# A change to a kernel

A Trainium2 kernel in raw Bass. Each change is traced through the code before it is run; then its result is given, and at the end why.

## The inputs

From the reference program:

~~~python
kernel_name = 'mk_gnn_resnorm_d2_gnn_r32_2d070c'
~~~

The reference program's inputs, by name, type and shape:

~~~text
x: float32 [3125, 64]
src: int32 [53125]
dst: int32 [53125]
edge_attr_3: float32 [53125, 3]
edge_attr_64: float32 [53125, 64]
L0_gnn_W: float32 [8, 64, 64]
L0_gnn_root: float32 [64, 64]
L0_gnn_gamma: float32 [64]
L0_gnn_beta: float32 [64]
L1_gnn_W1: float32 [64, 128]
L1_gnn_b1: float32 [128]
L1_gnn_W2: float32 [128, 64]
L1_gnn_b2: float32 [64]
L1_gnn_bn_gamma: float32 [64]
L1_gnn_bn_beta: float32 [64]
~~~

## The kernel

This version passes the check below. Parts that the changes do not touch are left out, as marked.

~~~python
import math
from contextlib import ExitStack
import concourse.bass as bass
from concourse import mybir
F32 = mybir.dt.float32
I32 = mybir.dt.int32
I16 = mybir.dt.int16
U8 = mybir.dt.uint8
F8 = mybir.dt.float8e4
BF16 = mybir.dt.bfloat16
ALU = mybir.AluOpType
ACT = mybir.ActivationFunctionType
AX = mybir.AxisListType
def gnn_two_layers(nc, x, src, dst, ea3, ea64, wk_d, root_d, gamma0, beta0,
                   w1_d, b1_d, w2_d, b2_d, gamma1, beta1, out):
    P = 128
    N, C = x.shape
    E = src.shape[0]
    NK = wk_d.shape[0]
    HID = w1_d.shape[1]
    D = ea3.shape[1]
    SLOTS = 4
# ... lines 23 to 29 stand in the diff
    WIN = 12
    KIN = NK + 1
    ZW = KIN * WIN
    RW = CH * WIN
    NR = -(-(N + WIN) // RW)
    NPAD = NR * RW
    PN = 125
    EVEN = PN // 16 * 16
    NT = N // PN
# ... lines 39 to 49 left out
    GROUP = 2
    GWIN = 20
    PAIRS = NT * GWIN
    G = T // GROUP
    GPC = CH // GROUP
    NA = -(-(N + GWIN) // 4) * 4
    MB = 2
# ... lines 57 to 59 left out
    NAB = -(-N // AB)
    SPLIT = 3
    OVER_AT = 3
    WARM = 12
    TPP = 2 * TPA
# ... lines 65 to 70 stand in the diff
    SHARES = {t: range(NT * (t - 1) // 6, NT * t // 6) for t in range(1, 7)}
    PIECES = (range(0, 7), range(7, 13), range(13, 19), range(19, NT))
    HIGH_BITS = -0x0F0F0F10
    COUNT_SCALE = 512.0
    NOWHERE = -8192.0
    MAGIC = 12582912.0
    EPS = 1e-5
    assert N == PN * NT and NB <= 4 and BLK == 4 and D == 3 and NK == 8 and NAB == 7 and NB * TPP >= NT > (NB - 1) * TPP
    assert NCH // STEP == NT + 1 and GPC == 4
    assert all(N - (T - (FINAL - 2 * (NB - 1 - b)) * CH) * (WIN - 1) >= b * TPB * PN for b in range(1, NB))
    assert N - (T - FINAL * CH) * (WIN - 1) >= NE and 0 < NT - EARLY <= TPB
    assert NCH % SLOTS == 0 and TAKE_TO <= NCH - SLOTS and TAKE_TO * CH * P <= E
    assert 0 <= LASTROWS < TB and P == 2 * C and HID == P and FULL == T - 1 and GPC % MB == 0
    ctx = ExitStack()
    with ctx:
        def sb(name, shape, dt=F32):
            return ctx.enter_context(nc.sbuf_tensor(name, shape, dt))
# ... lines 88 to 94 stand in the diff
        comb = sb("comb", [P, T + STEP * CH])
        srcp = sb("srcp", [P, T + STEP * CH])
        missed_row = sb("missed_row", [P, 1])
        missed_any = sb("missed_any", [1, 2], I32)
        base_f = sb("base_f", [1, T + 1])
        base = sb("base", [1, T], I32)
        turn = sb("turn", [1, G], I32)
        basis = sb("basis", [P, T + STEP * CH, KIN])
# ... lines 103 to 138 left out
        u = sb("u", [P, N])
        hid = rows[:, :, :, :].rearrange("p s t c -> p (s t c)")[:, 0:N]
        xroot = u[0:PN, 0:NT * C].rearrange("p (t c) -> p t c", c=C)
        xt = sb("xt", [C, PN])
        codes = [u[:, N - (2 - b) * (HOTS // 4):N - (1 - b) * (HOTS // 4)].bitcast(U8) for b in range(2)]
        hots = [u[0:PN, N - (2 - b) * (HOTS // 4):N - (1 - b) * (HOTS // 4)].bitcast(F8) for b in range(2)]
        made = z_sb[0:TAKES, :, :, :, :].rearrange("p b t k w -> p (b t k w)")
        src_taken = made[:, HOTS // 4:HOTS // 4 + P].bitcast(I32)
        made = made[:, 0:HOTS // 4].bitcast(U8)
        above = whot[0:TAKES, :, :, :].rearrange("p s t w -> p (s t w)")[:, 0:HOTS // 2].bitcast(I16)
        tile_starts = sb("tile_starts", [P, NT])
# ... lines 150 to 156 stand in the diff
        zero = sb("zero", [P, 1])
        ident = sb("ident", [P, P])
        ones = sb("ones", [P, P])
        iota_i = pair[:, 0, 0:2, :].rearrange("p t w -> p (t w)").bitcast(I32)
        iota_h = sb("iota_h", [P, PAIRS], I16)
        wk = sb("wk", [C, NK, C])
# ... lines 163 to 186 left out
        ln_sum = sb("ln_sum", [PN, NT])
        ln_sq_sum = sb("ln_sq_sum", [PN, NT])
# ... lines 189 to 192 left out
        over_row = sb("over_row", [PN, 1])
        fb_idx = sb("fb_idx", [P, 1], I32)
        fb_rel = sb("fb_rel", [P, 2])
        fb_hot = sb("fb_hot", [P, RW])
# ... lines 197 to 203 left out
        ps = ctx.enter_context(nc.psum_tensor("ps", [P, 8, 512], F32))
        z_ps, t_ps, m_ps = ps[:, 0:2, :], ps[:, 2:4, :], ps[:, 4:4 + MB, :]
# ... lines 206 to 217 left out
        codes_loaded = [sem("codes_loaded0"), sem("codes_loaded1")]
        hots_ready, taken, taken_kept = sem("hots_ready"), sem("taken"), sem("taken_kept")
# ... lines 220 to 227 left out
        rel_ready, beyond_ready = sem("rel_ready"), sem("beyond_ready")
        base_spread, missed_ready, missed_summed, flag_ready = (
            sem("base_spread"), sem("missed_ready"), sem("missed_summed"), sem("flag_ready"))
        over_ready, over_summed, over_flag_ready = sem("over_ready"), sem("over_summed"), sem("over_flag_ready")
        xt_turned, xt_ready, xroot_done, xroot_ready = (
            sem("xt_turned"), sem("xt_ready"), sem("xroot_done"), sem("xroot_ready"))
        idx_ready, idx_loaded = sem("idx_ready"), sem("idx_loaded")
# ... lines 235 to 239 left out
        whot_used = sem("whot_used")
        z_done, zsb_ready = sem("z_done"), sem("zsb_ready")
        t_ready, added = sem("t_ready"), sem("added")
# ... lines 243 to 286 left out
        dve_step = sem("dve_step")
        zero_ready, agg_cleared = sem("zero_ready"), sem("agg_cleared")
# ... lines 289 to 326 left out
        def _(sp):
# ... lines 328 to 340 left out
            for at in (slice(0, EVEN), slice(EVEN, PN)):
                sp.dma_start(x_raw[at], node_major(x)[at]).then_inc(x_loaded, 16)
# ... lines 343 to 350 left out
            def load_ea(c, s):
                sp.wait_ge(z_done, c * 2 + 2)
                sp.dma_start(rows[:, s, :, C:P], ea64_full[:, bass.ds(c * CH, CH), :]).then_inc(ea_loaded[s], 16)
            def load_x(n):
                sp.wait_ge(xt_turned, n)
                sp.sem_inc(begun, 1)
                sp.dma_start(x_now[:, :], x[bass.ds(n * PN, PN), :]).then_inc(x_copied, 16)
            def load_codes(c, par):
                sp.dma_start(codes[par], codes_dram[bass.ds(c - TAKE_FROM, 1), :].to_broadcast([P, HOTS])
# ... lines 360 to 366 stand in the diff
                c = i * SLOTS + s
                load_ea(c, s)
                if s % STEP == 0:
                    load_x(i * (SLOTS // STEP) + (s // STEP - 1))
                if taken_too:
                    sp.wait_ge(taken, c - TAKE_FROM)
                    sp.sem_inc(begun, 1)
                    load_codes(c, s % 2)
            with sp.Fori(1, TAKE_TO // SLOTS) as i:
# ... lines 376 to 385 left out
            sp.wait_ge(added, reached(1) * CH + 2 * CH)
            load_counts(0, 1)
            for s in range(SLOTS - 1):
                load_chunk(NCH // SLOTS - 1, s, taken_too=False)
                if s == 1:
                    sp.wait_ge(added, reached(2) * CH + 2 * CH)
                    load_counts(0, 2)
            sp.wait_ge(taken, TAKES + 1)
            sp.wait_ge(taken_kept, TAKES)
            for at in (slice(0, EVEN), slice(EVEN, PN)):
                sp.dma_start(x_nm[at], node_major(x)[at]).then_inc(late_loaded, 16)
# ... lines 397 to 402 left out
            sp.wait_ge(z_done, NCH * 2)
# ... lines 404 to 407 left out
            sp.wait_ge(added, reached(3) * CH + 2 * CH)
            load_counts(0, 3)
            sp.wait_ge(flag_ready, 1)
            flag = sp.value_load(missed_any[0:1, 0:1], min_val=0, max_val=1 << 30)
            with sp.If(flag > 0):
                sp.wait_ge(agg_done, 1)
                with sp.Fori(0, FULL) as t:
                    sp.wait_ge(fb_added[0], t * NR + 1)
                    sp.dma_start(rows[:, 0, 0, C:P], ea64[bass.ds(t * P, P), :]).then_inc(fb_ea, 16)
# ... lines 417 to 421 left out
            for b in range(NB):
# ... lines 423 to 425 left out
                for at in (slice(0, EVEN), slice(EVEN, PN)):
                    sp.dma_start(tiles_of(node_major(out)[at], 1, b), tiles_of(res[at], 1, b)).then_inc(out_stored, 16)
            sp.wait_ge(out_stored, 32 * NB)
        @block.gpsimd
        def _(pool):
            nc.gpsimd.memset(ident[:, :], 0.0).then_inc(pool_step, 1)
            nc.gpsimd.iota(own_i[:, :], pattern=[[0, 1]], base=-PN, channel_multiplier=1).then_inc(iota_ready, 1)
            nc.gpsimd.iota(iota_i[:, :], pattern=[[1, PAIRS]], base=0, channel_multiplier=0).then_inc(iota_ready, 1)
# ... lines 434 to 462 stand in the diff
                    pool.wait_ge(fb_added[layer], t * NR + 1)
                    pool.sem_inc(begun, 1)
                    pool.indirect_dma_start(
                        rows[:, 0, 0, 0:C], None, of,
                        bass.IndirectOffsetOnAxis(ap=fb_idx[:, 0:1], axis=0)).then_inc(fb_fetched[layer], 16)
            pool.wait_ge(flag_ready, 1)
            flag = pool.value_load(missed_any[0:1, 0:1], min_val=0, max_val=1 << 30)
# ... lines 470 to 478 left out
        def _(pe):
# ... lines 480 to 512 left out
            def carry_over(c, g, par):
                t = g * GROUP + GROUP - 1
                at = pe.value_load(bass.AP(turn, offset=c * GPC + g, ap=[[G, 1], [1, 1]]))
# ... lines 516 to 534 left out
            def take_rows(c, par, t):
                if t == min(SHARES):
                    pe.wait_ge(hots_ready, c - (TAKE_FROM - 1))
                    if not isinstance(c, int) or c > TAKE_FROM:
                        pe.wait_ge(taken_kept, c - TAKE_FROM)
# ... lines 540 to 550 left out
            pe.wait_ge(t_ready, 2)
            count_pairs(0, 0, 0)
            count_pairs(0, 0, 1).then_inc(m_ready, 1)
            def chunk(i, s, first=False, turns=True, one_taken=True, takes_next=True):
                c, par = i * SLOTS + s, s % 2
                prev, two = 1 - par, i * (SLOTS // STEP) + s // STEP
                for t in range(CH):
# ... lines 558 to 570 left out
                    if t % (CH // 2) == 0:
                        pe.wait_ge(gathered[s][half], second_half(i, c, s) if half else i * GATHERED + GATHERED)
                        pe.wait_ge(zsb_ready, c * 2 + (half + 1))
                    if one_taken and t == TAKEN:
                        pe.wait_ge(taken_kept, c - (TAKE_FROM - 1))
                    at = (t % (CH // 2)) * ZW
# ... lines 577 to 580 left out
                    if t == CH // 2 - 1 and not first:
                        pe.wait_ge(zsb_ready, c * 2 + 2)
                        if par == 0:
                            pe.wait_ge(xroot_ready, two + 1)
# ... lines 585 to 590 left out
                pe.wait_ge(added, c * CH + CH)
                count_edges(par, whot[:, par, :, :]).then_inc(whot_used, 1)
# ... lines 593 to 597 left out
            def fold_early(e, b):
# ... lines 599 to 602 left out
                if e == 0:
                    pe.wait_ge(added, reached(b) * CH + 2 * CH)
# ... lines 605 to 622 left out
            def last_chunk(i, s):
                c, half_of = i * SLOTS + s, CH // 2
                z_of, hot_of = z_sb[:, 1, :, :, :], whot[:, 1, :, :]
                def products(ts, bank):
                    for t in range(ts.start, ts.stop):
                        at = (t - ts.start) * ZW
# ... lines 629 to 631 left out
                pe.wait_ge(zsb_ready, c * 2 + 2)
# ... lines 633 to 646 left out
                pe.wait_ge(added, c * CH + CH)
                count_edges(1, hot_of, half)
                pe.wait_ge(zsb_ready, c * 2 + 3)
                sum_ea(1, z_of, half)
                through_kernels(1, z_of, t_ready, half)
                pe.wait_ge(adj_kept, KEPT + G)
                for n in range(2):
# ... lines 654 to 657 left out
                    else:
                        pe.wait_ge(gathered[s][1], second_half(i, c - SLOTS, s) + STEP * 16)
                    products(ts, 1 - n)
                    pe.wait_ge(zsb_ready, c * 2 + (4 + n))
                    sum_ea(2 + n, z_of, ts)
# ... lines 663 to 682 stand in the diff
            sum_early(0)
            last_chunk(NCH // SLOTS - 1, SLOTS - 1)
            pe.wait_ge(flag_ready, 1)
            flag = pe.value_load(missed_any[0:1, 0:1], min_val=0, max_val=1 << 30)
            with pe.If(flag > 0):
                pe.wait_ge(agg_done, 1)
                with pe.Fori(0, T) as t:
                    with pe.Fori(0, NR) as r:
# ... lines 691 to 714 left out
            pe.wait_ge(added, T + 2 * CH)
            pe.wait_ge(adj_kept, KEPT + G)
# ... lines 717 to 812 left out
        def _(act):
            with nc.allow_non_contiguous_dma(reason="the first chunk's list of indices"):
                act.dma_start(idx[:, 0:CH], src[0:CH * P].rearrange("(t p) -> p t", p=P)).then_inc(idx_loaded, 16)
            act.dma_start(src_taken, src[TAKE_FROM * CH * P:TAKE_TO * CH * P].rearrange(
                "(c t e) -> c t e", t=CH, e=P)[:, TAKEN, :]).then_inc(src_taken_loaded, 16)
            act.wait_ge(zero_ready, 1)
            nc.scalar.copy(agg[:, :, :].rearrange("p a n -> p (a n)"), zero[:, :].to_broadcast([P, 2 * NPAD])
                           ).then_inc(agg_cleared, 1)
            def lay_out(first, to, n=IDXS):
                nc.scalar.copy(bass.AP(idx, offset=to, ap=[[AHEAD * CH, P], [1, n]]),
                               src_col[:, bass.ds(first, n)]).then_inc(idx_ready, 1)
# ... lines 824 to 829 left out
            act.wait_ge(zero_ready, 4)
# ... lines 831 to 835 left out
            nc.scalar.activation(made, above, ACT.Relu, scale=-1.0, bias=top[0:TAKES, 0:1]).then_inc(prepared, 1)
# ... lines 837 to 846 left out
            def make_hots(i, par, piece):
                if piece == 0:
                    act.wait_ge(codes_loaded[par], i * 16 + 16 * par)
                js = PIECES[piece]
                of = codes[par][:, js.start * P:js.stop * P]
                last = nc.scalar.activation(of, of, ACT.Abs_reciprocal_sqrt, bias=own[:, 0:1], scale=SHARP)
                if piece == len(PIECES) - 1:
                    last.then_inc(hots_ready, 1)
            def keep_xroot(i):
                act.wait_ge(xroot_done, i + 1)
                nc.scalar.copy(xroot[:, bass.ds(i, 1), :].rearrange("p t c -> p (t c)"), xroot_ps
                               ).then_inc(xroot_ready, 1)
# ... lines 859 to 865 left out
            def keep_z(c, par, half):
                if half == 0:
                    act.wait_ge(t_ready, c + 1)
                act.wait_ge(z_done, c * 2 + (2 * SLOTS + half + 1))
                n = CH // 2
                nc.scalar.copy(z_sb[:, par, half * n:(half + 1) * n, :, :],
                               z_ps[:, half, 0:n * ZW].rearrange("p (w k n) -> p w k n", w=n, k=KIN)
                               ).then_inc(zsb_ready, 1)
            def square_early(e, b):
                act.wait_ge(early_centred[e], NB - 1)
# ... lines 876 to 882 stand in the diff
                        keep_pairs(c, g)
                        if g == 1 and par in takes:
                            make_hots(i, par, 0)
                            make_hots(i, par, 1)
                        if g == 0 and not (first and par == 0):
                            keep_z(i * STEP + (par - 1), 1 - par, 1)
                        elif g == 1 and final and par == 1:
                            for b in range(1, NB - 1):
# ... lines 891 to 918 stand in the diff
                first = CH // 2 + n * STEP
                nc.scalar.copy(z_sb[:, 1, first:first + STEP, :, :],
                               z_ps[:, 1 - n, 0:STEP * ZW].rearrange("p (w k n) -> p w k n", w=STEP, k=KIN)
                               ).then_inc(zsb_ready, 1)
            act.wait_ge(eps_ready, 1)
            nc.scalar.activation(unused[:, :], eps[0:PN, :], ACT.Sqrt)
            def copy_fb_idx(layer):
                with act.Fori(0, T) as t:
                    act.wait_ge(fb_added[layer], t * NR + 1)
                    nc.scalar.copy(fb_idx[:, 0:1], src_col[:, bass.ds(t, 1)]).then_inc(fb_idx_ready[layer], 1)
# ... lines 929 to 938 left out
            act.wait_ge(flag_ready, 1)
# ... lines 940 to 1026 left out
        def _(dve):
            steps = [0]
            def then_wait(instruction):
                steps[0] += 1
                instruction.then_inc(dve_step, 1)
                dve.wait_ge(dve_step, steps[0])
            nc.vector.memset(zero[:, :], 0.0).then_inc(zero_ready, 1)
# ... lines 1034 to 1036 left out
            nc.vector.memset(ones[:, :], 1.0).then_inc(ones_ready, 1)
            nc.vector.memset(eps[:, :], EPS).then_inc(eps_ready, 1)
            nc.vector.memset(base_f[0:1, T:T + 1], float(N))
            nc.vector.memset(fb_rel[:, :], 0.0).then_inc(z_done, 2 * SLOTS)
            nc.vector.memset(unused[:, :], 0.0).then_inc(taken, 1)
            nc.vector.memset(top[:, :], PN + 1.0).then_inc(zero_ready, 1)
            dve.wait_ge(iota_ready, 2)
# ... lines 1044 to 1049 stand in the diff
            dve.wait_ge(dst_loaded, 48)
# ... lines 1051 to 1068 stand in the diff
            nc.vector.scalar_tensor_tensor(out=srcp[:, 0:T], in0=srcj[:, :], scalar=-float(PN), in1=srcf[:, :],
                                           op0=ALU.mult, op1=ALU.add)
            dve.wait_ge(ends_ready, BASE_F)
            dve.wait_ge(ends_ready, DST_COL)
            dve.wait_ge(base_spread, 1)
            nc.vector.tensor_tensor(rel[:, 0:T], dst_col[:, :], ps[:, 6, 0:T], ALU.subtract).then_inc(rel_ready, 1)
            then_wait(nc.vector.tensor_tensor(
                in_group.rearrange("p (g n) -> p g n", n=GROUP), dst_col[:, :].rearrange("p (g n) -> p g n", n=GROUP),
                ps[:, 6, 0:T].rearrange("p (g n) -> p g n", n=GROUP)[:, :, 0:1].to_broadcast([P, G, GROUP]),
                ALU.subtract))
            nc.vector.scalar_tensor_tensor(out=comb[:, 0:T], in0=srcj[:, :], scalar=float(GWIN),
                                           in1=in_group[:, :], op0=ALU.mult, op1=ALU.add)
            nc.vector.tensor_tensor(beyond[:, :], dst_col[:, :], ps[:, 4, 0:T], ALU.is_gt).then_inc(beyond_ready, 1)
            then_wait(nc.vector.tensor_tensor(group_steps[0:1, 0:G], base_f[0:1, GROUP:T + 1:GROUP], base_f[0:1, 0:T:GROUP],
                                              ALU.subtract))
            then_wait(nc.vector.tensor_scalar(turn[0:1, :], group_steps[0:1, 0:G], 0.0, float(GWIN - 1), ALU.max, ALU.min))
# ... lines 1085 to 1090 left out
            then_wait(nc.vector.tensor_scalar(w_lohi[:, :, :, 0], w_lohi[:, :, :, 1], -1.0, 1.0, ALU.mult, ALU.add))
            for hi in range(2):
                last = nc.vector.tensor_tensor(w_pair[:, :, 2 * hi:2 * hi + 2], w_lohi[:, 0, :, :],
                                               w_lohi[:, 1, :, hi:hi + 1].to_broadcast([P, T, 2]), ALU.mult)
            then_wait(last)
            for hi in range(2):
# ... lines 1097 to 1103 stand in the diff
                dve.wait_ge(whot_ready, c)
                nc.vector.tensor_tensor(hot[:, :, :], iota_p.rearrange("p (a w) -> p a w", a=1).to_broadcast([P, CH, WIN]), each(rel[:, bass.ds(c * CH, CH)], WIN), ALU.is_equal
                                        ).then_inc(hot_ready, 1)
            def build_weights(c, par):
                dve.wait_ge(whot_used, c)
                dve.wait_ge(hot_ready, c + 1)
                nc.vector.tensor_tensor(
                    whot[:, par, :, :].rearrange("p t (k w) -> p t k w", k=KIN),
                    hot[:, :, :].rearrange("p t (a w) -> p t a w", a=1).to_broadcast([P, CH, KIN, WIN]),
                    basis[:, bass.ds(c * CH, CH), :].rearrange("p t (k a) -> p t k a", a=1
                                                               ).to_broadcast([P, CH, KIN, WIN]),
                    ALU.mult).then_inc(whot_ready, 1)
# ... lines 1116 to 1124 left out
            def starts_of(c, ts):
                return [dve.value_load(bass.AP(base, offset=c * CH + t, ap=[[T, 1], [1, 1]])) for t in ts]
            def add_window(c, par, start, t):
                view = bass.AP(agg, offset=start, ap=[[2 * NPAD, P], [NPAD, 2], [1, WIN]])
                dve.wait_ge(added, c * CH + (t + 2 * CH))
                nc.vector.tensor_tensor(
                    view, view, sum_banks[:, par, 0:2 * RW].rearrange("p (a w) -> p a w", a=2)[:, :, t * WIN:(t + 1) * WIN],
                    ALU.add).then_inc(added, 1)
            def add_windows(c, par, at, ts=range(CH), later=0):
# ... lines 1134 to 1146 stand in the diff
            for c in range(STEP):
                for half in range(2):
                    build_pairs(c, c, half)
                    for t in range(half * CH // 2, (half + 1) * CH // 2):
# ... lines 1151 to 1172 stand in the diff
            nc.vector.scalar_tensor_tensor(out=x_rest, in0=x_raw, scalar=COUNT_SCALE, in1=xs_part(0), op0=ALU.mult,
                                           op1=ALU.subtract).then_inc(xs_left, 1)
            def keep_taken(i, par):
                c, slot = i * STEP + (par + 1), ((i + par) & 1) * 2 + (1 - par)
                dve.wait_ge(taken, c - (TAKE_FROM - 2))
                nc.vector.tensor_reduce(
                    bass.AP(rows, offset=slot * (CH * P) + TAKEN * P, ap=[[SLOTS * CH * P, P], [1, C]]),
                    taken_ps.rearrange("p (n c) -> p c n", n=PARTS), AX.X, ALU.add).then_inc(taken_kept, 1)
            def two_chunks(i, first=False, takes=True):
                for par in range(STEP):
                    c, after, before = i * STEP + par, i * STEP + (par + STEP), i * STEP + (par - 1)
                    adds = not (first and par == 0)
                    if adds:
                        at = starts_of(before, range(0, 2))
                    dve.wait_ge(m_ready, c * GPC + (GPC // 2 + 1))
                    build_pairs(after, par, 0)
                    if adds:
                        at += starts_of(before, range(2, 4))
                        dve.wait_ge(t_ready, before + 3)
                    for t in range(CH // 2):
                        if adds:
                            add_window(before, 1 - par, at[t], t)
                        build_node(after, par, t)
                    place_edges(after)
                    if adds:
                        at += starts_of(before, range(4, 5))
                    dve.wait_ge(m_ready, c * GPC + (GPC + 1))
                    if takes:
                        keep_taken(i, par)
                    build_pairs(after, par, 1)
                    if adds:
                        at += starts_of(before, range(5, 7))
                    for t in range(CH // 2, CH):
                        if adds:
                            add_window(before, 1 - par, at[t], t)
                        build_node(after, par, t)
# ... lines 1209 to 1219 stand in the diff
            def per_node(v, layer, b):
                return nodes_of(v, layer, b).rearrange("p (t a) -> p t a", a=1).to_broadcast(
                    [PN, len(bank_tiles(layer, b)), C])
            def begin_early(e, b):
                dve.wait_ge(early_folded[e], b)
# ... lines 1225 to 1229 left out
                nc.vector.tensor_tensor(tiles_of(h_early, 0, b),
                                        ps[0:PN, 7, 0:TPB * C].rearrange("p (t c) -> p t c", c=C),
                                        per_node(inv_cnt, 0, b), ALU.mult).then_inc(early_step[e], 1)
                dve.wait_ge(early_step[e], 4 * b - 1)
                dve.wait_ge(xroot_ready, bank_tiles(0, b)[-1] + 2)
# ... lines 1235 to 1237 left out
                nc.vector.tensor_reduce(early_sums[:, b - 1, :], tiles_of(h_early, 0, b).rearrange("p t c -> p c t"),
                                        AX.X, ALU.add).then_inc(early_summed[e], 1)
            def centre_early(e):
                dve.wait_ge(mean_ready[e], 1)
                for b in range(1, NB):
                    nc.vector.scalar_tensor_tensor(out=tiles_of(h_early, 0, b), in0=spread(ps[0:PN, 7, 0:C], 0, b),
                                                   scalar=-1.0 / NE, in1=tiles_of(h_early, 0, b), op0=ALU.mult,
                                                   op1=ALU.add).then_inc(early_centred[e], 1)
            def sum_early_squares(e, b):
# ... lines 1247 to 1254 stand in the diff
                two_chunks(i, takes=False)
                for b in range(1, NB):
                    if (i + 1) * STEP == reached(b) + 3:
                        begin_early(0, b)
            add_windows(NCH - 3, 1, places[0])
# ... lines 1260 to 1262 left out
            at, ends_at = places[1], places[2]
            dve.wait_ge(flag_ready, 1)
# ... lines 1265 to 1270 left out
            dve.wait_ge(added, T + 2 * CH)
            dve.sem_inc(agg_done, 1)
            def all_ranges(t, layer, into, of):
                nc.vector.tensor_copy(fb_rel[:, 0:1], dst_col[:, bass.ds(t, 1)]).then_inc(fb_step[layer], 1)
                with dve.Fori(0, NR) as r:
# ... lines 1276 to 1294 left out
                    nc.vector.tensor_tensor(view, view, of, ALU.add).then_inc(fb_added[layer], 1)
# ... lines 1296 to 1309 left out
            def sum_late(of, n, done):
                nc.vector.tensor_reduce(bank_sums[:, n, :], tiles_of(of, 0, 0).rearrange("p t c -> p c t"),
                                        AX.X, ALU.add).then_inc(done, 1)
            def scale_all(b):
                nc.vector.tensor_tensor(tiles_of(h, 0, b), tiles_of(h if b == 0 else h_early, 0, b),
                                        spread(scale[:, :], 0, b), ALU.mult).then_inc(scaled, 1)
            def shift_all(b, shift):
                dve.wait_ge(scaled, b + 1)
                nc.vector.tensor_tensor(tiles_of(h, 0, b), tiles_of(h, 0, b), spread(shift, 0, b),
                                        ALU.add).then_inc(y_ready, 1)
            def sum_nodes(b):
                nc.vector.tensor_reduce(nodes_of(ln_sum, 0, b), tiles_of(h, 0, b), AX.X, ALU.add).then_inc(ln_summed, 1)
# ... lines 1322 to 1330 left out
            def scale_nodes(layer, b, to, ready):
# ... lines 1332 to 1334 left out
                nc.vector.tensor_tensor(tiles_of(to, layer, b), tiles_of(h, layer, b), per_node(ln_rstd, layer, b),
                                        ALU.mult).then_inc(ready, 1)
            late = bank_tiles(0, 0)
            dve.wait_ge(xroot_ready, NT + 1)
            then_wait(nc.vector.scalar_tensor_tensor(out=tiles_of(h, 0, 0), in0=spread(ps[0:PN, 7, 0:C], 0, 0),
                                                     scalar=-1.0 / NE, in1=tiles_of(xroot, 0, 0), op0=ALU.mult, op1=ALU.add))
            dve.wait_ge(counted, 1)
            then_wait(nc.vector.tensor_scalar(nodes_of(inv_cnt, 0, 0), ps[0:PN, 4, len(late) * C:len(late) * (C + 1)],
                                              1.0, None, ALU.max))
            then_wait(nc.vector.reciprocal(nodes_of(inv_cnt, 0, 0), nodes_of(inv_cnt, 0, 0)))
            dve.wait_ge(folded, 1)
            then_wait(nc.vector.tensor_tensor(undivided[:, :, :],
                                              ps[0:PN, 5, 0:len(late) * C].rearrange("p (t c) -> p t c", c=C),
                                              per_node(inv_cnt, 0, 0), ALU.mult))
            nc.vector.tensor_tensor(tiles_of(h, 0, 0), tiles_of(h, 0, 0), undivided[:, :, :], ALU.add).then_inc(h_ready, 1)
# ... lines 1350 to 1354 left out
            then_wait(nc.vector.tensor_scalar(mean_sq, all_sums, 1.0 / N, None, ALU.mult))
            then_wait(nc.vector.tensor_tensor(mean_sq, mean_sq, mean_sq, ALU.mult))
# ... lines 1357 to 1359 left out
            nc.vector.scalar_tensor_tensor(out=var, in0=all_squares, scalar=1.0 / N, in1=mean_sq, op0=ALU.mult,
                                           op1=ALU.subtract).then_inc(var_known, 1)
            dve.wait_ge(late_loaded, 112)
            dve.wait_ge(std_ready, 1)
            then_wait(nc.vector.reciprocal(std[:, :], std[:, :]))
            then_wait(nc.vector.tensor_tensor(scale[:, :], std[:, :], vecs[:, 0, :], ALU.mult))
            then_wait(nc.vector.scalar_tensor_tensor(out=mean_sq, in0=all_sums, scalar=-1.0 / N, in1=scale[:, :],
                                                     op0=ALU.mult, op1=ALU.mult))
            then_wait(nc.vector.tensor_tensor(mean_sq, mean_sq, vecs[:, 1, :], ALU.add))
# ... lines 1369 to 1379 left out
            def leave_hi(c):
                dve.wait_ge(hi_ready, c + 1)
                nc.vector.tensor_tensor(tiles_of(sq, 0, c), tiles_of(x1, 0, c), tiles_of(table, 0, c)[:, :, 0:C],
                                        ALU.subtract).then_inc(hi_left, 1)
            def leave_lo(c):
                dve.wait_ge(mid_ready, c + 1)
                nc.vector.tensor_tensor(tiles_of(table, 0, c)[:, :, 2 * C:3 * C], tiles_of(sq, 0, c),
                                        tiles_of(table, 0, c)[:, :, C:2 * C], ALU.subtract).then_inc(lo_ready, 1)
# ... lines 1388 to 1437 left out
            nc.vector.tensor_tensor(centring[:, :], centring[:, :], ident[:, :], ALU.add).then_inc(centring_ready, 1)
# ... lines 1439 to 1442 left out
            then_wait(last)
            words = adj[0:PN, :, :].bitcast(I32)
            then_wait(nc.vector.tensor_tensor(over[:, :], words[:, 0, :], words[:, 1, :], ALU.bitwise_or))
            for j in range(2, NT):
                then_wait(nc.vector.tensor_tensor(over[:, :], over[:, :], words[:, j, :], ALU.bitwise_or))
            then_wait(nc.vector.tensor_scalar(over[:, :], over[:, :], HIGH_BITS, None, ALU.bitwise_and))
            then_wait(nc.vector.tensor_scalar(over_f[:, :], over[:, :], 0.0, None, ALU.not_equal))
            nc.vector.reduce_sum(over_row[:, :], over_f[:, :], axis=AX.X).then_inc(over_ready, 1)
            dve.wait_ge(over_summed, 1)
            nc.vector.tensor_copy(missed_any[0:1, 1:2], ps[0:1, 7, 0:1]).then_inc(over_flag_ready, 1)
# ... lines 1453 to 1461 left out
            for b in range(NAB):
                n = min(AB, N - b * AB)
                dve.wait_ge(adj_summed, b + 1)
                nc.vector.scalar_tensor_tensor(out=u[C:P, b * AB:b * AB + n], in0=ps[C:P, b, 0:n],
                                               scalar=COUNT_SCALE, in1=agg[C:P, 1, b * AB:b * AB + n],
                                               op0=ALU.mult, op1=ALU.add).then_inc(u_dve_ready, 1)
                if b < NB:
                    then_wait(nc.vector.tensor_reduce(nodes_of(ln_sum, 1, b), tiles_of(x1, 1, b), AX.X, ALU.add))
# ... lines 1470 to 1475 left out
            then_wait(last)
# ... lines 1477 to 1480 left out
            then_wait(last)
            nc.vector.tensor_tensor(terms[:, 0:2], moments[:, 0:2], shares[:, 0:2], ALU.mult).then_inc(terms_ready, 1)
            nc.vector.tensor_tensor(terms[:, 2:3], moments[:, 0:1], shares[:, 2:3], ALU.mult).then_inc(terms_ready, 1)
# ... lines 1484 to 1487 left out
            then_wait(nc.vector.reciprocal(std_c[:, :], std_c[:, :]))
            dve.wait_ge(cols_loaded, 96)
            then_wait(nc.vector.tensor_tensor(scale_c[:, :], std_c[:, :], cols[:, 1:2], ALU.mult))
            nc.vector.scalar_tensor_tensor(out=shift_c[:, :], in0=ps[:, 7, 0:1], scalar=scale_c[:, 0:1], in1=cols[:, 2:3],
                                           op0=ALU.mult, op1=ALU.add).then_inc(shift_ready, 1)
# ... lines 1493 to 1496 left out
            def add_x1(q):
                ts = bank_tiles(1, q)
                dve.wait_ge(y_turned, q + 1)
                if len(ts) == TPP:
                    def by_half(v):
                        return tiles_of(v, 1, q).rearrange("p (a i) c -> p a i c", a=2)
                    nc.vector.tensor_tensor(
                        by_half(h), ps[0:PN, turned_bank(q), 0:TPP * C].rearrange("p (i a c) -> p a i c", a=2, c=C),
                        by_half(x_nm), ALU.add).then_inc(ln_centred[1], 1)
# ... lines 1506 to 1509 left out
            for k in range(NB + 1):
# ... lines 1511 to 1514 left out
                if k >= 1:
# ... lines 1516 to 1519 left out
                    nc.vector.tensor_tensor(
                        res[:, ts[0]:ts[-1] + 1, :], h[:, ts[0]:ts[-1] + 1, :],
                        ln_rstd[:, ts[0]:ts[-1] + 1].rearrange("p (t a) -> p t a", a=1).to_broadcast([PN, len(ts), C]),
                        ALU.mult).then_inc(out_ready, 1)
# ... lines 1524 to 1539 left out
~~~

## The check

Each version is built for the chip and then run in the instruction-level simulator with its race detector on. The run must end, and the outputs must be finite and agree with the reference within bounds. A version can fail by a data race, a semaphore race, a deadlock, NaN or inf, wrong values, a read of memory that it has not written, or a refusal by the build. The simulator fills memory that was never written with NaN and refuses most reads of bytes that still belong to an earlier tile.

## Change 1, to the kernel above

~~~diff
--- before.py
+++ after.py
@@ -23,7 +23,7 @@
     CH = 8
     T = -(-E // (P * CH * SLOTS)) * CH * SLOTS
     NCH = T // CH
-    AHEAD = SLOTS
+    AHEAD = 2 * SLOTS
     STEP = 2
     IDXS = STEP * CH
     GATHERED = CH // 2 * 16
@@ -65,6 +65,8 @@
     TAKEN = CH - 1
     TAKE_FROM, TAKE_TO = SLOTS - 1, NCH - 2 * SLOTS + 1
     TAKES = TAKE_TO - TAKE_FROM
+    LEAD = 3
+    assert (TAKE_TO - 1 - STEP) // STEP + 1 == (NCH - AHEAD) // STEP
     PARTS = 3
     HOTS = NT * P
     SHARP = 16384.0
@@ -88,7 +90,7 @@
         def sem(name):
             return ctx.enter_context(nc.semaphore(name))
         adj = sb("adj", [P, NT, NA], U8)
-        src_col = sb("src_col", [P, T + AHEAD * CH], I32)
+        src_col = sb("src_col", [P, T], I32)
         idx = sb("idx", [P, AHEAD * CH], I32)
         dst_col = sb("dst_col", [P, T])
         rel = sb("rel", [P, T + STEP * CH])
@@ -150,7 +152,8 @@
         top = sb("top", [P, 1])
         own = sb("own", [P, 1])
         own_i = sb("own_i", [P, 1], I32)
-        check = u[:, NT * C + PN:NT * C + PN + 3 * T].rearrange("p (n t) -> p n t", n=3)
+        CHECKED = (NT * C - 3 * T) // C
+        check = u[:, NT * C - 3 * T:NT * C].rearrange("p (n t) -> p n t", n=3)
         h_early = u[0:PN, NT * C + PN:NT * C + PN + EARLY * C].rearrange("p (t c) -> p t c", c=C)
         missed, beyond, real = check[:, 0, :], check[:, 1, :], check[:, 2, :]
         x_now = sb("x_now", [PN, C])
@@ -360,7 +363,6 @@
                              ).then_inc(codes_loaded[par], 16)
             for s in range(SLOTS):
                 load_ea(s, s)
-            sp.wait_ge(missed_ready, 1)
             sp.wait_ge(codes_stored, 16)
             load_codes(TAKE_FROM, TAKE_FROM % 2)
             def load_chunk(i, s, taken_too=True):
@@ -434,29 +436,30 @@
             pool.wait_ge(pool_step, 1)
             nc.gpsimd.affine_select(out=ident[:, :], in_=ident[:, :], compare_op=ALU.not_equal, fill=1.0,
                                     base=0, pattern=[[-1, P]], channel_multiplier=1).then_inc(ident_ready, 1)
-            def gather_chunk(i, s, in_step, last=False, one_taken=True):
-                c = i * SLOTS + s
-                if isinstance(i, int) and i == 0 and s < STEP:
-                    pool.wait_ge(idx_loaded if s == 0 else idx_ready, 16 if s == 0 else 1)
-                elif s % STEP == 0:
-                    pool.wait_ge(idx_ready, i * (SLOTS // STEP) + (s // STEP + 1))
+            def gather_chunk(r, n, in_step=True, last=False, one_taken=True):
+                c, s = r * AHEAD + n, n % SLOTS
+                if isinstance(r, int) and r == 0 and n < STEP:
+                    pool.wait_ge(idx_loaded if n == 0 else idx_ready, 16 if n == 0 else 1)
+                elif n % STEP == 0:
+                    pool.wait_ge(idx_ready, r * (AHEAD // STEP) + (n // STEP + 1))
                 pool.wait_ge(z_done, c * 2 + 2)
                 for t in range(TAKEN if one_taken else CH):
                     if in_step and t % (CH // 2) == 0:
-                        pool.wait_ge(zsb_ready, c * 2 + (t // (CH // 2) - 1))
+                        pool.wait_ge(zsb_ready, c * 2 + (t // (CH // 2) - LEAD))
                     if t == 0 or in_step and t % (CH // 2) == 0:
                         pool.sem_inc(begun, 1)
+                    at = (n % AHEAD) * CH + t
                     pool.indirect_dma_start(
                         rows[:, s, t, 0:C], None, x,
-                        bass.IndirectOffsetOnAxis(ap=idx[:, s * CH + t:s * CH + t + 1], axis=0)).then_inc(
+                        bass.IndirectOffsetOnAxis(ap=idx[:, at:at + 1], axis=0)).then_inc(
                             gathered[0][0] if last and CH // 2 <= t < CH - STEP else gathered[s][t // (CH // 2)], 16)
-            for s in range(SLOTS):
-                gather_chunk(0, s, in_step=False, one_taken=(s >= TAKE_FROM))
-            with nc.Fori(1, TAKE_TO // SLOTS, engines=[pool.engine], head_slot={pool.engine: 0}) as i:
-                for s in range(SLOTS):
-                    gather_chunk(i, s, in_step=True)
-            for c in range(TAKE_TO // SLOTS * SLOTS, NCH):
-                gather_chunk(c // SLOTS, c % SLOTS, in_step=True, last=(c == NCH - 1), one_taken=(c < TAKE_TO))
+            for c in range(SLOTS):
+                gather_chunk(0, c, in_step=False, one_taken=(c >= TAKE_FROM))
+            with nc.Fori(0, TAKE_TO // AHEAD, engines=[pool.engine], head_slot={pool.engine: 0}) as r:
+                for n in range(AHEAD):
+                    gather_chunk(r, SLOTS + n)
+            for c in range(TAKE_TO // AHEAD * AHEAD + SLOTS, NCH):
+                gather_chunk(c // AHEAD, c % AHEAD, last=(c == NCH - 1), one_taken=(c < TAKE_TO))
             def gather_again(of, layer):
                 with pool.Fori(0, T) as t:
                     pool.wait_ge(fb_idx_ready[layer], t + 1)
@@ -663,20 +666,19 @@
                     through_kernels(2 + n, z_of, t_ready, ts)
             for s in range(SLOTS):
                 if s == TAKE_FROM - 1:
-                    pe.wait_ge(flag_ready, 1)
                     pe.wait_ge(xs_left, 2)
                 chunk(0, s, first=(s == 0), one_taken=(s >= TAKE_FROM), takes_next=(s >= TAKE_FROM - 1))
-                if s == 1:
-                    pe.wait_ge(missed_ready, 1)
-                    nc.tensor.matmul(ps[0:1, 7, 0:1], missed_row[:, 0:1], ones[:, 0:1],
-                                     start=True, stop=True).then_inc(missed_summed, 1)
             with pe.Fori(1, NCH // SLOTS - 2) as i:
                 for s in range(SLOTS):
                     chunk(i, s)
+            pe.wait_ge(missed_ready, 1)
+            pe.wait_ge(taken_kept, TAKES)
+            nc.tensor.matmul(ps[0:1, 7, 0:1], missed_row[:, 0:1], ones[:, 0:1],
+                             start=True, stop=True).then_inc(missed_summed, 1)
             for c in range(NCH - 2 * SLOTS, NCH - 1):
                 chunk(c // SLOTS, c % SLOTS, turns=(c < NCH - STEP), one_taken=(c < TAKE_TO), takes_next=(c + 1 < TAKE_TO))
-                if c == TAKE_TO - 1:
-                    pe.wait_ge(taken_kept, TAKES)
+                if c == NCH - 2 * SLOTS:
+                    pe.wait_ge(flag_ready, 1)
                 for b in range(1, NB):
                     if c == reached(b) + 1:
                         fold_early(0, b)
@@ -876,7 +878,7 @@
                 if b == NB - 1:
                     act.wait_ge(early_sq_summed[e], 1)
                 nc.scalar.activation(early_squares(b), tiles_of(h_early, 0, b), ACT.Square).then_inc(early_squared[e], 1)
-            def two_chunks(i, first=False, final=False, takes=range(STEP)):
+            def two_chunks(i, first=False, final=False, takes=range(STEP), lays=True):
                 for par in range(STEP):
                     c = i * STEP + par
                     for g in range(GPC):
@@ -891,28 +893,31 @@
                                 square_early(0, b)
                         elif g == GPC // 2:
                             keep_z(c, par, 0)
+                            if par in takes:
+                                make_hots(i, par, 2)
+                                make_hots(i, par, 3)
                     if final:
                         continue
                     if par == 0:
                         keep_x(i)
                     else:
                         keep_xroot(i)
-                    if par in takes:
-                        make_hots(i, par, 2)
-                        make_hots(i, par, 3)
                     if first and par == 0:
                         act.wait_ge(xs_left, 1)
                         nc.scalar.copy(xs_part(1), x_rest).then_inc(prepared, 1)
-                if not final:
-                    lay_out((i * STEP + AHEAD) * CH, (i & 1) * IDXS)
+                if lays:
+                    lay_out((i * STEP + AHEAD) * CH, (i & (AHEAD // STEP - 1)) * IDXS)
             LAST_TAKES = (TAKE_TO - 1 - STEP) // STEP
             two_chunks(0, first=True, takes=(1,))
-            with nc.Fori(1, LAST_TAKES, engines=[act.engine], head_slot={act.engine: 0}) as i:
+            with nc.Fori(1, CHECKED, engines=[act.engine], head_slot={act.engine: 0}) as i:
+                two_chunks(i)
+            act.wait_ge(missed_ready, 1)
+            with nc.Fori(CHECKED, LAST_TAKES, engines=[act.engine], head_slot={act.engine: 0}) as i:
                 two_chunks(i)
             two_chunks(LAST_TAKES, takes=(0,))
             with nc.Fori(LAST_TAKES + 1, NCH // STEP - 1, engines=[act.engine], head_slot={act.engine: 0}) as i:
-                two_chunks(i, takes=())
-            two_chunks(NCH // STEP - 1, final=True, takes=())
+                two_chunks(i, takes=(), lays=False)
+            two_chunks(NCH // STEP - 1, final=True, takes=(), lays=False)
             square_early(0, NB - 1)
             for n in range(2):
                 act.wait_ge(z_done, (NCH - 1) * 2 + (2 * SLOTS + 2 + n))
@@ -1044,6 +1049,17 @@
             nc.vector.tensor_scalar(own[:, :], own_i[:, :], SHARP, 0.64, ALU.mult, ALU.add).then_inc(zero_ready, 1)
             nc.vector.tensor_scalar(tile_starts[:, :], iota_i[:, 0:NT], -float(PN), 1.0, ALU.mult, ALU.add
                                     ).then_inc(zero_ready, 1)
+            nc.vector.tensor_copy(iota_h[:, :], iota_i[:, 0:PAIRS]).then_inc(zero_ready, 1)
+            nc.vector.memset(basis[:, :, NK], 1.0)
+            nc.vector.memset(basis[:, T:T + STEP * CH, 0:NK], 0.0)
+            nc.vector.memset(comb[:, T:T + STEP * CH], -1.0)
+            nc.vector.memset(srcp[:, T:T + STEP * CH], 0.0)
+            nc.vector.memset(rel[:, T:T + STEP * CH], -1.0)
+            nc.vector.memset(fb_hot[:, :], 0.0).then_inc(added, 2 * CH)
+            nc.vector.memset(ln_sq_sum[:, :], 0.0).then_inc(zsb_ready, 2)
+            nc.vector.memset(over_row[:, :], 0.0).then_inc(whot_used, 1)
+            nc.vector.memset(ln_sum[:, :], 0.0).then_inc(xroot_ready, 1)
+            nc.vector.memset(t_ps, 0.0).then_inc(t_ready, 2)
             dve.wait_ge(src_loaded, 48)
             nc.vector.tensor_copy(src_rows_f[:, 0:BLK - 1, :], src_rows[:, 0:BLK - 1, :])
             nc.vector.tensor_copy(src_rows_f[0:TB, BLK - 1, :], src_rows[0:TB, BLK - 1, :]).then_inc(ends_f_ready, 1)
@@ -1051,18 +1067,12 @@
             nc.vector.tensor_copy(dst_rows_f[:, 0:BLK - 1, :], dst_rows[:, 0:BLK - 1, :])
             nc.vector.tensor_copy(dst_rows_f[0:TB, BLK - 1, :], dst_rows[0:TB, BLK - 1, :]).then_inc(ends_f_ready, 1)
             dve.wait_ge(turned, SRC)
-            nc.vector.tensor_copy(src_col[:, T:T + AHEAD * CH], ps[:, 4, 0:AHEAD * CH])
             nc.vector.tensor_copy(srcf[:, :], ps[:, 4, 0:T])
             nc.vector.tensor_copy(src_col[:, 0:T], ps[:, 4, 0:T]).then_inc(ends_ready, 1)
             dve.wait_ge(turned, DST)
             nc.vector.tensor_copy(base_f[0:1, 0:T], ps[0:1, 5, 0:T]).then_inc(ends_ready, 1)
             nc.vector.tensor_copy(base[0:1, 0:T], ps[0:1, 5, 0:T]).then_inc(ends_ready, 1)
             nc.vector.tensor_copy(dst_col[:, :], ps[:, 5, 0:T]).then_inc(ends_ready, 1)
-            nc.vector.memset(basis[:, :, NK], 1.0)
-            nc.vector.memset(basis[:, T:T + STEP * CH, 0:NK], 0.0)
-            nc.vector.memset(comb[:, T:T + STEP * CH], -1.0)
-            nc.vector.memset(srcp[:, T:T + STEP * CH], 0.0)
-            nc.vector.memset(rel[:, T:T + STEP * CH], -1.0)
             dve.wait_ge(ends_ready, SRC_COL)
             then_wait(nc.vector.tensor_scalar(srcj[:, :], srcf[:, :], 1.0 / PN, -0.496, ALU.mult, ALU.add))
             then_wait(nc.vector.tensor_scalar(srcj[:, :], srcj[:, :], MAGIC, -MAGIC, ALU.add, ALU.add))
@@ -1097,7 +1107,6 @@
                 last = nc.vector.tensor_tensor(basis[:, 0:T, 4 * hi:4 * hi + 4], w_pair[:, :, :],
                                                w_lohi[:, 2, :, hi:hi + 1].to_broadcast([P, T, 4]), ALU.mult)
             then_wait(last)
-            then_wait(nc.vector.tensor_copy(iota_h[:, :], iota_i[:, 0:PAIRS]))
             def each(v, n):
                 return v.rearrange("p (t a) -> p t a", a=1).to_broadcast([P, v.shape[-1], n])
             def place_edges(c):
@@ -1134,13 +1143,9 @@
                 dve.wait_ge(t_ready, c + (3 + later))
                 for t in ts:
                     add_window(c, par, at[t], t)
-            nc.vector.memset(fb_hot[:, :], 0.0).then_inc(added, 2 * CH)
             dve.wait_ge(agg_cleared, 1)
             nc.vector.memset(adj[0:PN, :, N:NA], 0).then_inc(adj_kept, KEPT)
-            nc.vector.memset(fb_rel[:, :], 0.0).then_inc(zsb_ready, 2)
-            nc.vector.memset(over_row[:, :], 0.0).then_inc(whot_used, 1)
-            nc.vector.memset(ln_sum[:, :], 0.0).then_inc(xroot_ready, 1)
-            nc.vector.memset(t_ps, 0.0).then_inc(t_ready, 2)
+            dve.wait_ge(zero_ready, 5)
             then_wait(nc.vector.tensor_copy(iota_p, iota_h[:, 0:WIN]))
             dve.wait_ge(ends_ready, BASE)
             dve.wait_ge(prepared, CODES)
@@ -1151,22 +1156,6 @@
                         build_node(c, c, t)
                 place_edges(c)
                 build_weights(c, c)
-            dve.wait_ge(rel_ready, 1)
-            dve.wait_ge(beyond_ready, 1)
-            then_wait(nc.vector.tensor_scalar(real[:, :], dst_col[:, :], 0.0, None, ALU.is_ge))
-            then_wait(nc.vector.scalar_tensor_tensor(out=missed[:, :], in0=rel[:, 0:T], scalar=0.0, in1=real[:, :],
-                                                     op0=ALU.is_lt, op1=ALU.mult))
-            then_wait(nc.vector.tensor_tensor(missed[:, :], missed[:, :], beyond[:, :], ALU.add))
-            steps_of_tiles, steps_of_groups = beyond[0:1, :], real[0:1, 0:G]
-            nc.vector.tensor_tensor(steps_of_tiles, base_f[0:1, 1:T + 1], base_f[0:1, 0:T], ALU.subtract)
-            then_wait(nc.vector.tensor_tensor(steps_of_groups, base_f[0:1, GROUP:T + 1:GROUP], base_f[0:1, 0:T:GROUP],
-                                              ALU.subtract))
-            for steps_in, n, bound, op in ((steps_of_tiles, T, 1, ALU.is_lt), (steps_of_tiles, T, WIN - 1, ALU.is_gt),
-                                           (steps_of_groups, G, GWIN - 1, ALU.is_gt)):
-                then_wait(nc.vector.scalar_tensor_tensor(out=missed[0:1, 0:n], in0=steps_in, scalar=float(bound),
-                                                         in1=missed[0:1, 0:n], op0=op, op1=ALU.add))
-            then_wait(nc.vector.tensor_tensor(missed[0:1, 0:1], missed[0:1, 0:1], base_f[0:1, 0:1], ALU.add))
-            nc.vector.reduce_sum(missed_row[:, :], missed[:, :], axis=AX.X).then_inc(missed_ready, 1)
             def xs_part(n):
                 return xs[0:PN, :, n * C:(n + 1) * C]
             dve.wait_ge(prepared, XS_HI)
@@ -1209,11 +1198,28 @@
                         if adds and t == CH // 2:
                             at += starts_of(before, range(7, 8))
                     build_weights(after, par)
+            def check_tiles():
+                dve.wait_ge(rel_ready, 1)
+                dve.wait_ge(beyond_ready, 1)
+                then_wait(nc.vector.tensor_scalar(real[:, :], dst_col[:, :], 0.0, None, ALU.is_ge))
+                then_wait(nc.vector.scalar_tensor_tensor(out=missed[:, :], in0=rel[:, 0:T], scalar=0.0, in1=real[:, :],
+                                                         op0=ALU.is_lt, op1=ALU.mult))
+                then_wait(nc.vector.tensor_tensor(missed[:, :], missed[:, :], beyond[:, :], ALU.add))
+            steps_of_tiles, steps_of_groups = beyond[0:1, :], real[0:1, 0:G]
+            def check_steps():
+                nc.vector.tensor_tensor(steps_of_tiles, base_f[0:1, 1:T + 1], base_f[0:1, 0:T], ALU.subtract)
+                then_wait(nc.vector.tensor_tensor(steps_of_groups, base_f[0:1, GROUP:T + 1:GROUP], base_f[0:1, 0:T:GROUP],
+                                                  ALU.subtract))
+                for steps_in, n, bound, op in ((steps_of_tiles, T, 1, ALU.is_lt), (steps_of_tiles, T, WIN - 1, ALU.is_gt),
+                                               (steps_of_groups, G, GWIN - 1, ALU.is_gt)):
+                    then_wait(nc.vector.scalar_tensor_tensor(out=missed[0:1, 0:n], in0=steps_in, scalar=float(bound),
+                                                             in1=missed[0:1, 0:n], op0=op, op1=ALU.add))
+            def sum_missed():
+                then_wait(nc.vector.tensor_tensor(missed[0:1, 0:1], missed[0:1, 0:1], base_f[0:1, 0:1], ALU.add))
+                nc.vector.reduce_sum(missed_row[:, :], missed[:, :], axis=AX.X).then_inc(missed_ready, 1)
             two_chunks(0, first=True, takes=False)
             dve.wait_ge(prepared, XS_MID)
             nc.vector.tensor_tensor(xs_part(2), x_rest, xs_part(1), ALU.subtract).then_inc(xs_left, 1)
-            dve.wait_ge(missed_summed, 1)
-            nc.vector.tensor_copy(missed_any[0:1, 0:1], ps[0:1, 7, 0:1]).then_inc(flag_ready, 1)
             nc.vector.tensor_tensor(fold[:, :], ident[:, 0:C], ident[:, C:P], ALU.add).then_inc(fold_ready, 1)
             def spread(v, layer, b):
                 return v.rearrange("p (a c) -> p a c", a=1).to_broadcast([PN, len(bank_tiles(layer, b)), C])
@@ -1247,8 +1253,16 @@
                 dve.wait_ge(early_squared[e], b)
                 nc.vector.tensor_reduce(early_sums[:, b - 1, :], early_squares(b).rearrange("p t c -> p c t"),
                                         AX.X, ALU.add).then_inc(early_sq_summed[e], 1)
-            with nc.Fori(1, NCH // STEP - 1 - SLOTS // STEP - 1, engines=[dve.engine], head_slot={dve.engine: 0}) as i:
+            two_chunks(1)
+            check_tiles()
+            two_chunks(2)
+            check_steps()
+            two_chunks(3)
+            sum_missed()
+            with nc.Fori(4, NCH // STEP - 1 - SLOTS // STEP - 1, engines=[dve.engine], head_slot={dve.engine: 0}) as i:
                 two_chunks(i)
+            dve.wait_ge(missed_summed, 1)
+            nc.vector.tensor_copy(missed_any[0:1, 0:1], ps[0:1, 7, 0:1]).then_inc(flag_ready, 1)
             places = []
             for i in range(NCH // STEP - 1 - SLOTS // STEP - 1, NCH // STEP - 1):
                 places.append(starts_of(NCH - 3 + len(places), range(CH)))
~~~

### Trace

1. The hunks, in the diff's order.
   - `AHEAD` goes from 4 to 8: `idx` ring, `lay_out`, gathers.
   - `LEAD = 3` is added with an assert on trips.
   - `src_col` loses its tail columns.
   - `check` moves inside `u` from column `NT*C+PN` to `NT*C-3*T`; `CHECKED` is new.
   - SP loses `wait_ge(missed_ready, 1)` before `load_codes(TAKE_FROM, ...)`.
   - Pool: `gather_chunk` is reindexed by rounds of 8, with looser `zsb_ready` waits.
   - PE: the `missed_row` matmul into bank 7 and the `flag_ready` wait move late.
   - ACT: `make_hots` pieces 2 and 3 move earlier, `lays` is new, the loop is split at `CHECKED`.
   - DVE: memsets move ahead of the loads; src_col's tail copy goes; the missed check is split after `two_chunks(1)`, `(2)`, `(3)`; the flag copy moves after the loop.

2. Sizes. `P == 2*C` gives C = 64. `NCH // STEP == NT + 1` gives NCH = 2(NT+1) and T = 8*NCH = 16(NT+1). N = 125*NT. The assert NCH % 4 == 0 makes NT odd; NT = 25 is used as the worked case: NCH = 52, T = 416, N = 3125, TAKE_TO = 45, TAKES = 42. The new assert reads (45-1-2)//2+1 = 22 against (52-8)//2 = 22, so it holds. It holds for other even NCH too: both sides are (NCH-8)//2.

3. The index ring. Does `lay_out((i*2+8)*8, (i & 3)*16)` overwrite indices still wanted? At i = 0 it writes chunks 8, 9 over places of chunks 0, 1. ACT has by then passed `keep_xroot(0)`, whose `xroot_done` PE raises after chunk 1's products, with both halves gathered. At i = 21 it reads columns 400 to 415, the last of 416, so the removed tail is not read there. Later trips have `lays=False`. Pool reads place `(n % 8)*8 + t`; with r = 0, n = 4..11 are chunks 4..11, waiting idx_ready 3, 4, 5, 6. The loop ends at r = 4, chunk 43, and the tail begins at 5*8+4 = 44. The chunk sequence is complete. The initial lay-outs are in omitted lines.

4. The row slots. Could the looser `zsb_ready` wait let Pool overwrite rows in use? Slot s is guarded by `z_done >= c*2+2`; with the initial 8, chunk 4 needs 10, both halves of chunk 0 on PE. That wait stays, so the slot's release rests on it and not on LEAD. The value 2c-3 at c = 4 is 5, reached by first-half keeping of chunk 1.

5. The moved memsets. `t_ps` is banks 2 and 3, and the `src` and `dst` transposes that DVE reads are in banks 4 and 5. `zsb_ready` gets its 2 from the `ln_sq_sum` memset, `iota_h` now increments `zero_ready`, and DVE waits for 5 before reading it; the increments are the zero memset 1, top, own, tile_starts, iota_h, five in all among printed ones. ACT's `wait_ge(zero_ready, 4)` shows the first four finished only if increments complete in order; the DVE queue is strict FIFO, and any omitted increments are not visible. This place shows no fault.

6. The late flag. PE waits `taken_kept >= 42` before chunk 44. DVE's loop runs i = 4..21, and `keep_taken(21, 1)` handles chunk 44, giving 42; it needs m_ready 43*4+5 = 177. PE counts a group pair ahead (`count_pairs(0, 0, 1)` before chunk 0), so 177 is plausible by the end of chunk 43; the increments themselves are left out. DVE then waits `missed_summed`, and PE sends it before chunk 44. PE's `flag_ready` wait follows after chunk 44. No cycle appears in printed lines.

7. `check` against `xroot`. New `check` is columns 352..1599: missed 352..767, beyond 768..1183, real 1184..1599. CHECKED = 352//64 = 5. `keep_xroot(4)` writes 256..319; `keep_xroot(5)` writes 320..383, and ACT waits `missed_ready` first. DVE sends that after `two_chunks(3)`. This overlap is closed.

8. `check` against `codes`. HOTS = NT*128 = 3200 bytes, 800 fp32 columns. `codes[0]` starts at N - 2*800 = 1525 and runs to 2324; `codes[1]` is 2325..3124. Does `real` stay below 1525? It runs to 1599. In general codes begin at 125NT - 64NT = 61NT, and `check` ends at 64NT, so 3NT columns, 75 here, are shared whatever NT is. All 128 partitions are involved: the load is broadcast to `[P, HOTS]`, and `real[:, :]` is written over P.

9. Is the shared range ordered by something else? The old `sp.wait_ge(missed_ready, 1)` kept every code load behind the check; it is gone. The first load is chunk 3 into `codes[1]`, outside the overlap. `load_chunk(1, 0)` loads chunk 4 into `codes[0]`, with `z_done >= 10` and `taken >= 1`, the latter given by the memset. DVE reaches `check_tiles()` after `two_chunks(1)`, whose `keep_taken(1, 1)` takes c = 4 and waits `taken >= 3`, so chunk 4's hots have been used by then. The chunk 4 load is therefore ordered before the write of `real`.

10. The next user of `codes[0]` is chunk 6. `load_chunk(1, 2)` waits `z_done >= 14` (chunk 2 finished), `xt_turned >= 2` from its `load_x`, and `taken >= 3`. The last is the same value that DVE has just passed. None of these waits carries an event after `check_tiles()`. On its side `check_tiles()` waits only for `rel_ready`, `beyond_ready` and its own `dve_step`, and `two_chunks(1)` needs no `codes_loaded`. So the DMA write of `codes[0]` bytes 0..299 and the DVE write `tensor_scalar(real[:, :], ...)` on columns 1525..1599 are unordered. `scalar_tensor_tensor(... in1=real[:, :])` also reads those columns beside the DMA. The Trainium skill's overview says engines are independent processors and unsynced access to the same memory is a real hazard.

11. ACT adds to it. `make_hots(2, 0, 0)` waits only `codes_loaded[0] >= 32` and rewrites tiles 0..6 of `codes[0]` in place, those 300 bytes included. If DVE lands later, chunk 6's hots are damaged; if the DMA lands in between, `missed` takes garbage. Either value fault follows from the same missing order.

12. Weighing. The index ring, row slots and `xroot` close on the printed waits; the late flag rests partly on omitted lines. The overlap of `real` with `codes[0]` is arithmetic for every NT, and no printed wait separates the chunk 6 load from `check_tiles()`. The forecast is a data race on `u`, reported before any comparison of values.

Verdict before the run: it fails with a data race (chance of passing: 6 in 100).

### Result

The version failed with a data race.

~~~text
RaceCondition: Single-core race (core 0)
WRITE(u) without proper synchronization with prior op WRITE(u) that updates codes_loaded0 to 32, but this WRITE only waited on codes_loaded0 >= 16. The prior op is SDMA packets on HWDGE queue of SP (qSPDynamicHW) engines 0,1,2,3,4,5,6,7,8,9,10,11,12,13,14,15 (#33 on engine 0).
Prior Instruction I-173 :  SP DMACopy out=[dt.uint8@u_set+6100:[[12500, 128], [1, 3200]], R64[SP_bcreg0_lo:SP_bcreg0_hi]] in=[dt.uint8@codes_scratch_set:R[SP_tmp_171][[0, 128], [1, 3200]], R64[SP_bcreg0_lo:SP_bcreg0_hi]] queue=qSPDynamicHW mode=Copy oob_is_err=True cce_op=AluOpType.bypass single_packet=False ant_dge_precooked=True  update:S[codes_loaded0]+=16
Current Instruction I-4907 : DVE TensorScalarPtr wait:S[beyond_ready]>=1 out=[dt.float32@u_set+1184:[[3125, 128], [1, 416]]] in=[dt.float32@dst_col_set:[[416, 128], [1, 416]], 0] op0=AluOpType.is_ge reverse0=False op1=AluOpType.bypass reverse1=False apply_transpose=False is_tensor_scalar_addr=False is_scalar_tensor_tensor=False is_tensor_tensor_scan=False negate_second_output=False  update:S[dve_step]++1
~~~

## Trying a fix

Step 10, with the overlap of step 8: the DVE write at u+1184 is `real`, columns 1184 to 1599; the SP write at byte 6100 is `codes[0]` from column 1525, whose second load brings `codes_loaded0` to 32. A repair must separate their columns.

~~~diff
--- before.py
+++ after.py
@@ -153,6 +153,6 @@
         own = sb("own", [P, 1])
         own_i = sb("own_i", [P, 1], I32)
-        CHECKED = (NT * C - 3 * T) // C
-        check = u[:, NT * C - 3 * T:NT * C].rearrange("p (n t) -> p n t", n=3)
+        CHECKED = (N - HOTS // 2 - 3 * T) // C
+        check = u[:, N - HOTS // 2 - 3 * T:N - HOTS // 2].rearrange("p (n t) -> p n t", n=3)
         h_early = u[0:PN, NT * C + PN:NT * C + PN + EARLY * C].rearrange("p (t c) -> p t c", c=C)
         missed, beyond, real = check[:, 0, :], check[:, 1, :], check[:, 2, :]
~~~

`check` becomes columns 277 to 1524, just below `codes[0]`. `CHECKED` falls to 4: `keep_xroot(4)` starts at 256, behind `missed_ready`. The earlier ACT wait could deadlock, but printed waits of `two_chunks(3)` need ACT work only through i = 3: `keep_taken(3, 1)` takes chunk 8, whose hots are made there. Left-out users of columns 277 to 351, or a fault around the late flag, remain the main risks. Chance of passing: 79 in 100.

The patched version passed the check.

The run confirms that moving `check` to columns 277 to 1524 cures the fault in the simulator; the patched version was not run on a chip. It keeps every part of the change and gives up one possible overlap: ACT's trip 4 now waits for `missed_ready`, where trip 5 did before. No deadlock appeared; the try's argument on that rested partly on `m_ready` increments in left-out lines, so only the run settles it, for the simulator. The worry about left-out users of columns 277 to 351 was unfounded here: the run reported no conflict there. The try's sentence that a repair must separate the columns was too strict: a semaphore sent after `check_tiles()` and awaited before chunk 6's code load would also order the two writes (not run).

## Why change 1 failed

The rule comes from the message: the DVE write to `u` must be ordered with the later of two loads into the same bytes, and an order with the earlier load does not supply that. Before the change, `sp.wait_ge(missed_ready, 1)` held every code load behind the check. A chip would be exposed too: the overview page calls unsynced access to the same memory a real hazard, and a late DVE write would spoil chunk 6's codes (not run).

The trace in hindsight. The verdict and the forecast of a data race on `u` were right. Steps 8 to 10 decided it. One clause is too strong: step 10 says that `two_chunks(1)` "needs no `codes_loaded`", but its `keep_taken(1, 1)` rests, through `taken >= 3`, on `codes_loaded0 >= 16`, as step 9 implies and the message shows; it does not rest on 32, so the conclusion stands. Step 6 rested on left-out `m_ready` increments and called 177 only "plausible"; step 5 counted the printed `zero_ready` increments and could not see whether others were left out; step 3 left the initial lay-outs open. The patched version keeps the ring, the late flag and the moved memsets and passes, which settles these doubts for the simulator only. Step 11's consequences for the values were not run.

To carry over. When a scratch view moves inside a shared buffer and a wait that held back another user is dropped, compute both column ranges and, where they overlap, follow the waits of every later access to the shared columns, not only those of the first load.
